# A change to a kernel

A Trainium2 kernel in raw Bass. Each change is traced through the code before it is run; then its result is given, and at the end why.

## The inputs

The reference program's inputs, by name, type and shape:

~~~text
x: float32 [16, 128, 256]
ctx_1024: float32 [16, 128, 256]
mask_BxS2_bf0: bool [16, 128]
L0_attn_ln1_g: float32 [256]
L0_attn_ln1_b: float32 [256]
L0_attn_w_qkv: float32 [256, 768]
L0_attn_b_qkv: float32 [768]
L0_attn_w_out: float32 [256, 256]
L0_attn_b_out: float32 [256]
L0_attn_ln2_g: float32 [256]
L0_attn_ln2_b: float32 [256]
L0_attn_w1: float32 [256, 1024]
L0_attn_b1: float32 [1024]
L0_attn_w2: float32 [1024, 256]
L0_attn_b2: float32 [256]
L0_xattn_Wq: float32 [256, 256]
L0_xattn_bq: float32 [256]
L0_xattn_Wk: float32 [256, 256]
L0_xattn_bk: float32 [256]
L0_xattn_Wv: float32 [256, 256]
L0_xattn_bv: float32 [256]
L0_xattn_Wo: float32 [256, 256]
L0_xattn_bo: float32 [256]
L0_ffn_norm1_w: float32 [256]
L0_ffn_norm2_w: float32 [256]
L0_ffn_wq: float32 [256, 256]
L0_ffn_wk: float32 [256, 256]
L0_ffn_wv: float32 [256, 256]
L0_ffn_wo: float32 [256, 256]
L0_ffn_router_w: float32 [256, 8]
L0_ffn_sh_gate: float32 [256, 512]
L0_ffn_sh_up: float32 [256, 512]
L0_ffn_sh_down: float32 [512, 256]
L0_ffn_e_gate: float32 [8, 256, 512]
L0_ffn_e_up: float32 [8, 256, 512]
L0_ffn_e_down: float32 [8, 512, 256]
L1_attn_WQ: float32 [16, 16, 256]
L1_attn_WK: float32 [16, 16, 256]
L1_attn_WV: float32 [16, 16, 256]
L1_attn_WO: float32 [256, 256]
L1_attn_gamma: float32 [256]
L1_attn_beta: float32 [256]
L1_xattn_Wq: float32 [256, 256]
L1_xattn_bq: float32 [256]
L1_xattn_Wk: float32 [256, 256]
L1_xattn_bk: float32 [256]
L1_xattn_Wv: float32 [256, 256]
L1_xattn_bv: float32 [256]
L1_xattn_Wo: float32 [256, 256]
L1_xattn_bo: float32 [256]
L1_ffn_gate_w: float32 [16, 256]
L1_ffn_gate_b: float32 [16]
L1_ffn_We1: float32 [16, 256, 128]
L1_ffn_be1: float32 [16, 128]
L1_ffn_We2: float32 [16, 128, 256]
L1_ffn_be2: float32 [16, 256]
L1_ffn_We3: float32 [16, 256, 128]
L1_ffn_be3: float32 [16, 128]
L1_ffn_ws1: float32 [256, 256]
L1_ffn_bs1: float32 [256]
L1_ffn_ws2: float32 [256, 256]
L1_ffn_bs2: float32 [256]
L1_ffn_ws3: float32 [256, 256]
L1_ffn_bs3: float32 [256]
~~~

## The kernel

This version passes the check below. Parts that the changes do not touch are left out, as marked.

~~~python
import numpy as np
import concourse.bass as bass
from concourse import mybir
from contextlib import ExitStack
P = 128
D = 256
KC = D // P
NT = 16
H = 16
HD = D // H
HB = 4
NG = H // HB
VW = 32
HC = P // HD
# ... lines 15 to 18 left out
ATT0, XATT0, ATT1, RET, XATT1 = range(5)
CROSS = (XATT0, XATT1)
ROTARY = (XATT0, RET)
TWO_NORMS = (ATT0, ATT1)
BRANCH = (ATT0, ATT1)
OUT_BIAS = (ATT0, XATT0, XATT1)
MLP, MOE0, MOE1 = range(3)
F_EXPERTS = {MLP: 2, MOE0: 1, MOE1: 2}
# ... lines 27 to 35 left out
GROUPS, GT = 4, 4
# ... lines 37 to 40 left out
C_ID, C_CAUSAL, C_BAND, C_HEAD, C_IOTA, C_CLAMP, C_ZKEYS = 0, 128, 256, 384, 392, 408, 409
# ... lines 42 to 86 left out
class Tile:
    def __init__(self, l, t, p):
        self.l, self.t, self.p = l, t, p
    def back(self, d):
        if isinstance(self.t, int) and self.t < d:
            return Tile(self.l - 1, self.t - d + NT, (self.p + d) % 2) if self.l else None
        return Tile(self.l, self.t - d, (self.p + d) % 2)
# ... lines 94 to 96 left out
PER_TILE = {"scores_out": (NG,) * 5, "p_sub": (NG, NG, NG, 0, NG), "probs": (NG, NG, NG, 0, NG),
            "pT_out": (NG, NG, NG, 0, NG), "pT_sb": (NG, NG, NG, 0, NG), "ret_sb": (0, 0, 0, NG, 0),
            "dve_ln": (2, 1, 1, 1, 1), "dve_sm": (2 * NG, NG, NG, 0, NG),
            "dve_o": (2, 1, 1, 4, 1), "pool_r": (2, 1, 2, 1, 1), "pool_m": (0, 3, 0, 3, 0)}
def increments(name, l):
    if name in PER_TILE:
        return PER_TILE[name][l]
    return int(l in SOME.get(name, range(5)))
def reached(name, tile, k=None):
    per = increments(name, tile.l)
    base = sum(increments(name, l) * NT for l in range(tile.l))
    return tile.t * per + (base + (per if k is None else k))
def build(nc, A):
# ... lines 110 to 113 left out
    with ctx:
# ... lines 115 to 187 left out
        with ExitStack() as shared:
# ... lines 189 to 196 left out
            km = at_attention("km", [P, KC, HC, P])
            qk = at_attention("qk", [P, 2, 2 * KC, P])
# ... lines 199 to 227 left out
        probs = probs_all[:].rearrange("p (g h k) -> p g h k", g=NG, h=HB)
        probsT = probsT_all[:].rearrange("p (g h k) -> p g h k", g=NG, h=HB)
        ps = ctx.enter_context(nc.psum_tensor("ps", [P, 8, 512], f32))
        B_O, B_T, B_QK, B_V = 4, 5, 6, 7
        ident = const[:, C_ID:C_ID + P]
        head_mask = const[:, C_HEAD:C_HEAD + HC]
# ... lines 234 to 238 left out
        S = {}
# ... lines 240 to 243 left out
        for name in ("var1 rstd1 u_norm var2 rstd2 v_norm base_sb uT_out hT_sb qk_out v_out qk_sb swapped km_sb va_sb "
                     "scores_out p_sub probs pT_out pT_sb ret_sb pv_out zero_exp o_norm oT_out oT_sb y_out x_done "
                     "sum_sb sum_out ctx_in0 ctx_in1 pad_mask pad_in gn_var gn_rstd zmax_sb gn_eps dve_ln dve_sm dve_o pool_r pool_m "
# ... lines 247 to 250 left out
        def wait(eng, name, tile, k=None):
            if tile is not None:
                eng.wait_ge(S[name], reached(name, tile, k))
# ... lines 254 to 257 left out
        def n_reached(name, f, t, k=None):
            per = {"dve_n": 1}.get(name, 1)
            layers = {"lg_out": (MOE0, MOE1), "lg_sb": (MOE0, MOE1)}.get(name, (MLP, MOE0, MOE1))
            return t * per + NT * per * sum(1 for g in layers if g < f) + (per if k is None else k)
        def pipeline(eng, layers, step):
# ... lines 263 to 274 stand in the diff
            def written_out(a, b):
                for s in range(a, b):
                    step({d: (s + d, (s + d) % 2) for d in range(-1, 3) if 0 <= s + d < NT})
            written_out(-2, 2)
            if in_full:
                written_out(2, 14)
            else:
                with eng.Fori(0, 6) as i:
                    for j in range(2):
                        step({d: (i * 2 + (2 + j + d), (2 + j + d) % 2) for d in range(-1, 3)})
# ... lines 285 to 287 left out
        def experts(eng, f, body):
            n, first = F_EXPERTS[f], 2 if f == MOE1 else 1
            for e in range(first):
                body(e, e % 2)
            pairs_ = (n - first - 1) // 2
            if pairs_ > 1:
                with eng.Fori(0, pairs_) as i:
                    for j in range(2):
                        body(i * 2 + (first + j), (first + j) % 2)
            else:
                pairs_ = 0
            for e in range(first + 2 * pairs_, n):
# ... lines 300 to 314 left out
        back_dram = {f: nc.dram_tensor("back_of_%d" % f, (2 * NT * P if f == MOE0 else F_TILES[f] * P, D), f32, kind="Internal").ap() for f in ROUTED}
        def before(f):
            return sum(F_EXPERTS[g] for g in range(f))
        def buffer(f, p):
            return (before(f) + p) % 2
# ... lines 320 to 323 left out
        def weights_reached(f, e):
            return e + (before(f) + 1)
        def units(name, f, e, g, k):
# ... lines 327 to 331 left out
            base = sum(per(fl) * F_EXPERTS[fl] * GROUPS for fl in range(f))
            return e * (per(f) * GROUPS) + (base + per(f) * g + k)
        def tiles_of(l, t):
            return Tile(l, t, t % 2)
        def at_tile(t):
            return bass.ds(t, 1)
        def output(tile):
            return ps[:, B_V, D:2 * D] if tile.l == RET else ps[:, B_QK, 0:D]
# ... lines 340 to 344 left out
        def _(sp):
# ... lines 346 to 361 left out
            def load_tiles(f):
                def load(j):
# ... lines 364 to 366 left out
                    elif j == 0 or f == MOE1 and j < 4:
# ... lines 368 to 376 left out
            def load_results(f):
                for b in range(BUFS):
                    sp.wait_ge(S["y_out%d" % b], 16 * rounds(f, F_TILES[f], b))
                back = back_dram[f].rearrange("(k t p) d -> p k t d", k=2, p=P)
                for g in range(GROUPS):
                    if g >= 2:
                        sp.wait_ge(S["combined"], (g - 1) * GT)
                    for k in range(2):
                        sp.dma_start(y_back[:, g % 2, k], back[:, k, g * GT:(g + 1) * GT]).then_inc(S["back_in%d" % (g % 2)], 16)
# ... lines 386 to 390 left out
            def load_experts(f):
                def load(e, p):
                    if isinstance(e, int) and e == 0:
                        wait(sp, "x_done", tiles_of(LAST[f], NT - 1))
                    else:
                        sp.wait_ge(S["w_lo_sb"], weights_reached(f, e - 1))
                    src = A["w_f%d" % f]
                    src = src[e] if isinstance(e, int) else src[bass.ds(e, 1)].rearrange("a p n -> (a p) n")
                    sp.dma_start(w_raw[:, 0:f_cols(f)], src).then_inc(S["w_raw_in"], 16)
# ... lines 400 to 406 left out
            def load_ctx(layers):
                def step(at):
                    if 2 in at and at[2].l in CROSS:
                        wait(sp, "v_out", at[2].back(2))
                        src = A["ctxT"][at[2].t] if isinstance(at[2].t, int) else \
                            A["ctxT"][bass.ds(at[2].t, 1)].rearrange("a p n -> (a p) n")
                        sp.dma_start(ctxT[:, at[2].p].rearrange("p c k -> p (c k)"), src).then_inc(S["ctx_in%d" % at[2].p], 16)
                pipeline(sp, layers, step)
# ... lines 415 to 420 left out
            load_attention(RET)
            load_attention(XATT1)
            load_ctx((RET, XATT1))
# ... lines 424 to 431 left out
        def _(pool):
# ... lines 433 to 441 left out
            def tables():
                nc.gpsimd.iota(iota_u[:], [[1, P]], base=0, channel_multiplier=0).then_inc(S["tokens_sb"], 1)
                nc.gpsimd.iota(nth_u[:], [[1, 1]], base=1, channel_multiplier=1).then_inc(S["tokens_sb"], 1)
# ... lines 445 to 498 left out
            def inverse_root(tile, which, p):
                var_, eps = ("var1", 1e-5) if which == 0 else ("var2", 1e-6 if tile.l == ATT1 else 1e-5)
                wait_apart(pool, (var_, reached(var_, tile)))
                nc.gpsimd.tensor_scalar(eps_sum[:, p], mv[:, p, 1:2], eps, None, ALU.add).then_inc(S["pool_r"], 1)
                wait(pool, "pool_r", tile, which + 1)
                nc.gpsimd.tensor_tensor(rstd[:, p, which:which + 1], eps_sum[:, p], half_neg[:, 0:1],
                                        ALU.pow).then_inc(S["rstd1" if which == 0 else "rstd2"], 1)
            def rotation(l):
                return const[:, C_ROT:C_DECAY].rearrange("p (l s m k) -> p l s m k", l=2, s=2, m=2 * KC)[:, ROTARY.index(l)]
            def cosines(tile):
                if tile.l in ROTARY:
                    wait(pool, "qk_sb", tile)
                    nc.gpsimd.tensor_tensor(qk_cos[:], qk[:, tile.p], rotation(tile.l)[:, 0], ALU.mult).then_inc(S["pool_m"], 1)
            def keys(tile):
                p = tile.p
                if tile.l in ROTARY:
                    r = rotation(tile.l)
                    wait(pool, "swapped", tile)
                    nc.gpsimd.tensor_tensor(qk_swap[:], qk_swap[:], r[:, 1], ALU.mult).then_inc(S["pool_m"], 1)
                    wait(pool, "pool_m", tile, 2)
                    nc.gpsimd.tensor_tensor(qk[:, p], qk_cos[:], qk_swap[:], ALU.add).then_inc(S["pool_m"], 1)
                if tile.l == XATT0:
                    two = tile.back(2)
                    if two is not None:
                        wait_apart(pool, ("scores_out", reached("scores_out", two)))
                    nc.gpsimd.tensor_copy(pad_bf[:, p:p + 1], pad_u8[:, at_tile(tile.t), :]).then_inc(S["pad_in"], 1)
                    wait_apart(pool, ("pad_in", reached("pad_in", tile)))
                    nc.gpsimd.tensor_scalar(pad_bf[:, p], pad_bf[:, p], -BIG, None, ALU.mult).then_inc(S["pad_mask"], 1)
            def base(tile):
                if tile.l == RET:
                    return
                t = at_tile(tile.t)
                if tile.l == ATT0 and isinstance(tile.t, int) and tile.t == 0:
                    pool.wait_ge(S["rows_in"], 16)
                wait_apart(pool, ("u_norm", reached("u_norm", tile)))
                dst = r_all if tile.l in BRANCH else x_all
                src = u[:, tile.p:tile.p + 1] if tile.l in BRANCH else x_all[:, t]
                if tile.l == ATT1:
                    nc.gpsimd.tensor_copy(dst[:, t], src).then_inc(S["base_sb"], 1)
                else:
                    b = {ATT0: "bo0", XATT0: "xbo", XATT1: "ybo"}[tile.l]
                    nc.gpsimd.tensor_tensor(dst[:, t], src, row(b).unsqueeze(1), ALU.add).then_inc(S["base_sb"], 1)
# ... lines 541 to 546 stand in the diff
                    nc.gpsimd.tensor_scalar(gn[:, tile.p, 1], gn[:, tile.p, 0], 1.0 / HD, 1e-5, ALU.mult,
# ... lines 548 to 560 stand in the diff
                        t, p = at[2]
                        wait_apart(pool, ("n_var", n_reached("n_var", f, t)))
                        per, eps = (1.0 / D, 1e-6) if f == MOE0 else (1.0, 1e-5)
                        nc.gpsimd.tensor_scalar(eps_sum[:, p], mv[:, p, 1:2], per, eps, ALU.mult,
                                                ALU.add).then_inc(S["pool_n"], 1)
                        pool.wait_ge(S["pool_n"], n_reached("pool_n", f, t))
                        nc.gpsimd.tensor_tensor(rstd[:, p, 0:1], eps_sum[:, p], half_neg[:, 0:1], ALU.pow).then_inc(S["n_rstd"], 1)
                wait(pool, "x_done", tiles_of(LAST[f], NT - 1))
                norm_pipeline(pool, step)
# ... lines 570 to 584 left out
            pipeline(pool, (ATT0,), step)
# ... lines 586 to 589 left out
            pipeline(pool, (XATT0, ATT1), step)
# ... lines 591 to 593 left out
            pipeline(pool, (RET, XATT1), step)
# ... lines 595 to 600 left out
        def _(pe):
            mm, tr = nc.tensor.matmul, nc.tensor.transpose
            def scores(tile, groups):
                p, last = tile.p, tile.back(1)
                mask = {ATT0: mask_bf[:, 0:1], XATT0: pad_bf[:, p:p + 1], XATT1: mask_bf[:, 1:2]}.get(tile.l)
                stationary = KC if tile.l == RET else 0
                for g in groups:
                    if g == 0:
                        wait(pe, "km_sb", tile)
                        if tile.l == XATT0:
                            wait(pe, "pad_mask", tile)
                    if last is not None:
                        wait(pe, "ret_sb" if last.l == RET else "pT_sb", last, g + 1)
                    c, j = g // 2, HB * (g % 2)
                    if mask is not None:
                        mm(ps[:, g, :].rearrange("p (h k) -> p h k", h=HB), id_bf[:], mask.to_broadcast([P, HB, P]),
                           start=True, stop=False)
                    mm(ps[:, g, :], qk[:, p, stationary + c, :], km[:, c, j:j + HB, :].rearrange("p h k -> p (h k)"),
                       start=mask is None, stop=True).then_inc(S["scores_out"], 1)
            def turn_in(tile):
                wait(pe, "v_norm" if tile.l in TWO_NORMS else "u_norm", tile)
                wait(pe, "hT_sb", tile.back(1))
                wait(pe, "oT_sb", tile.back(4))
                src = v if tile.l in TWO_NORMS else u
                for c in range(KC):
                    last = tr(ps[:, B_T, c * P:(c + 1) * P], src[:, tile.p, c * P:(c + 1) * P], ident)
# ... lines 627 to 634 stand in the diff
                for c in range(KC):
                    last = tr(ps[:, B_T, D + c * P:D + (c + 1) * P], o[:, tile.p, c * P:(c + 1) * P], ident)
                last.then_inc(S["oT_out"], 1)
            def last_of(tile):
                return tiles_of({ATT0: ATT0, XATT0: ATT1, ATT1: ATT1}.get(tile.l, XATT1), NT - 1)
            def project(tile):
# ... lines 641 to 644 left out
                wait(pe, "hT_sb", tile)
                if tile.l in CROSS:
                    pe.wait_ge(S["ctx_in%d" % p], (tile.t - p) * 8 + 16 + 16 * (NT // 2) * CROSS.index(tile.l))
                wait(pe, "qk_sb", tile.back(1))
                if tile.back(3) is not None and tile.back(3).l != RET:
                    wait(pe, "x_done", tile.back(3))
                kv = ctxT if tile.l in CROSS else hT
                for m in range(2 * KC):
                    for c in range(KC):
                        src = hT if m < KC else kv
                        last = mm(ps[:, B_QK, m * P:(m + 1) * P], w[:, c, m * P:(m + 1) * P], src[:, p, c, :],
                                  start=(c == 0), stop=(c == KC - 1))
                last.then_inc(S["qk_out"], 1)
            def project_values(tile):
# ... lines 659 to 661 left out
                wait(pe, "va_sb", tile.back(1))
                if tile.back(3) is not None and tile.back(3).l == RET:
                    wait(pe, "x_done", tile.back(3))
                for c in range(KC):
                    last = mm(ps[:, B_V, 0:D], kv[:, p, c, :], w[:, c, 2 * D:3 * D], start=(c == 0), stop=(c == KC - 1))
                last.then_inc(S["v_out"], 1)
            def out_project(tile, at):
# ... lines 669 to 675 stand in the diff
                    wait(pe, "x_done", tile.back(1))
                for c in range(KC):
                    last = mm(output(tile), oT[:, tile.p, c, :], w[:, c, :], start=(c == 0), stop=(c == KC - 1))
                last.then_inc(S["y_out"], 1)
            def turn_probs(tile, g):
                if tile.l != RET:
# ... lines 682 to 685 left out
            def weigh_values(tile, g):
                if g == 0:
                    wait(pe, "va_sb", tile)
                    last = tile.back(1)
                    if last is not None and last.l == RET:
# ... lines 691 to 693 left out
                wait(pe, "ret_sb" if tile.l == RET else "pT_sb", tile, g + 1)
# ... lines 695 to 697 left out
                if g == NG - 1:
                    last.then_inc(S["pv_out"], 1)
            def turn_sums(tile):
                wait(pe, "sum_sb", tile)
                for g in range(NG):
# ... lines 703 to 717 stand in the diff
                if 2 in at:
# ... lines 719 to 730 stand in the diff
                    weigh_values(now, 1)
                    turn_probs(now, 3)
                if 1 in at:
                    project_values(at[1])
# ... lines 735 to 743 stand in the diff
                        t, p = at[0]
                        pe.wait_ge(S["n_norm"], n_reached("n_norm", f, t))
                        if not isinstance(t, int) or t >= 2:
                            pe.wait_ge(S["n_sb"], n_reached("n_sb", f, t - 2))
                        src = v[:, p] if f == MLP else row_of[:, t]
                        for c in range(KC):
                            last = tr(ps[:, (B_T, B_QK)[p], c * P:(c + 1) * P], src[:, c * P:(c + 1) * P], ident)
                        last.then_inc(S["n_out"], 1)
                    if -1 in at and f != MLP:
                        t, p = at[-1]
                        w = router[:, :, 0:8] if f == MOE0 else router[:, :, 8:24]
                        pe.wait_ge(S["n_sb"], n_reached("n_sb", f, t))
                        for c in range(KC):
                            last = mm(logits(f)[:, at_tile(t)].rearrange("p a e -> p (a e)"), hT[:, p, c, :], w[:, c, :], start=(c == 0), stop=(c == KC - 1))
                        last.then_inc(S["lg_out"], 1)
                wait(pe, "x_done", tiles_of(LAST[f], NT - 1))
                norm_pipeline(pe, step, in_full=f != MLP)
            def feed_forward(f):
                n = F_CHUNKS[f]
                def three(out, parts, first, last):
                    for k, (a, b) in enumerate(parts):
                        ins = mm(out, a, b, start=first and k == 0, stop=last and k == 2)
# ... lines 766 to 796 left out
                def body(e, p):
                    for g in range(GROUPS):
# ... lines 799 to 803 left out
                        elif not (isinstance(e, int) and e == 0):
# ... lines 805 to 871 left out
            def tile_down(f, at):
                n = F_CHUNKS[f]
                w, first = w_tile(f, at.w), 2 * KC * n * P
# ... lines 875 to 877 left out
                for fc in range(n):
                    last = mm(ps[:, 4 + at.two, 0:D], h_in[:, at.two, fc * P:(fc + 1) * P],
                              w[:, first + fc * D:first + (fc + 1) * D], start=fc == 0, stop=fc == n - 1)
                last.then_inc(S["t_down"], 1)
            def tiles(f):
                n, lag = F_TILES[f], LAG[f]
                def step(i, k):
                    whole = not isinstance(i, int)
                    if whole or k + 1 < n:
                        tile_turn(f, Slots(f, i, k + 1))
                    if whole or k < n:
                        tile_up(f, Slots(f, i, k))
                    if whole or k >= lag:
                        tile_down(f, Slots(f, i, k - lag))
# ... lines 892 to 897 left out
                for k in range(1, body):
                    step(0, k)
                rounds_ = (n - body) // body
                with pe.Fori(0, rounds_) as i:
                    for k in range(body, 2 * body):
                        step(i, k)
                for k in range((rounds_ + 1) * body, n + lag):
                    step(0, k)
            pe.wait_ge(S["const_in"], 32)
            pe.wait_ge(S["setup"], 7)
            pipeline(pe, (ATT0,), step)
# ... lines 909 to 911 left out
            pipeline(pe, (XATT0, ATT1), step)
# ... lines 913 to 915 left out
            pipeline(pe, (RET, XATT1), step)
# ... lines 917 to 920 left out
        def _(act):
            def copy(dst, src, scale=None, bias=None):
                if scale is None and bias is None:
                    return nc.scalar.activation(dst, src, ACT.Copy)
                return nc.scalar.activation(dst, src, ACT.Identity, scale=1.0 if scale is None else scale,
                                            bias=0.0 if bias is None else bias)
            def exp(tile, g):
                if tile.l != RET:
                    wait(act, "p_sub", tile, g + 1)
                    nc.scalar.activation(probs[:, g], probs[:, g], ACT.Exp, scale=HD ** -0.5).then_inc(S["probs"], 1)
            def exp_zero_keys(tile):
                if tile.l == ATT0:
                    wait(act, "zmax_sb", tile)
                    nc.scalar.activation(den[:, tile.p], zmax[:, tile.p], ACT.Exp, scale=HD ** -0.5).then_inc(S["zero_exp"], 1)
# ... lines 935 to 942 stand in the diff
                    last = copy(hT[:, p].rearrange("p c k -> p (c k)"), ps[:, B_T, 0:D])
                else:
                    for c in range(KC):
                        last = copy(hT[:, p, c], ps[:, B_T, c * P:(c + 1) * P], vec(gain, c), shift and vec(shift, c))
                last.then_inc(S["hT_sb"], 1)
            def turn_out(tile):
                p = tile.p
                wait(act, "oT_out", tile)
                wait(act, "y_out", tile.back(2))
                if tile.l == RET:
                    for c in range(KC):
                        last = copy(oT[:, p, c], ps[:, B_T, D + c * P:D + (c + 1) * P], vec("gamma", c), vec("beta", c))
                else:
                    last = copy(oT[:, p].rearrange("p c k -> p (c k)"), ps[:, B_T, D:2 * D])
                last.then_inc(S["oT_sb"], 1)
            def queries_keys(tile):
                p = tile.p
                wait(act, "qk_out", tile)
                wait(act, "scores_out", tile.back(2))
                wait(act, "km_sb", tile.back(2))
                names = {ATT0: ("bq0", "bk0"), XATT0: ("xbq", "xbk"), XATT1: ("ybq", "ybk")}.get(tile.l)
                if names is None:
                    last = copy(qk[:, p].rearrange("p c k -> p (c k)"), ps[:, B_QK, :])
                else:
# ... lines 967 to 972 stand in the diff
                    wait(act, "pT_out", tile, g + 1)
                    if g == 0:
                        wait(act, "pv_out", last)
                    copy(probsT[:, g].rearrange("p h k -> p (h k)"), ps[:, g, :]).then_inc(S["pT_sb"], 1)
            def weighed(tile):
                wait(act, "pv_out", tile)
# ... lines 979 to 1009 stand in the diff
                    if 0 in at:
                        t, p = at[0]
                        act.wait_ge(S["n_out"], n_reached("n_out", f, t))
                        if not isinstance(t, int) or t >= 2:
                            act.wait_ge(S["fT_sb"], n_reached("fT_sb", f, t - 2))
                            if f != MLP:
                                act.wait_ge(S["lg_out"], n_reached("lg_out", f, t - 2))
                        if f == MOE1:
                            last = copy(hT[:, p].rearrange("p c k -> p (c k)"), ps[:, (B_T, B_QK)[p], 0:D])
                        else:
                            for c in range(KC):
                                last = copy(hT[:, p, c], ps[:, (B_T, B_QK)[p], c * P:(c + 1) * P], vec("ln2_g" if f == MLP else "n2_w", c),
                                            vec("ln2_b", c) if f == MLP else None)
                        last.then_inc(S["n_sb"], 1)
                        act.wait_ge(S["n_sb"], n_reached("n_sb", f, t))
                        copy(fT_hi[:, at_tile(t)], hT[:, p:p + 1]).then_inc(S["fT_hi_sb"], 1)
                norm_pipeline(act, step, lambda: high_weights(f, 0, 0, 0, 1))
# ... lines 1027 to 1036 left out
            def nth_of_slots(f):
                act.wait_ge(S["tile_hot"], f - MLP)
                n = F_TILES[f]
                copy(tile_in[:, :, 0:n], slot_tile[:, :, 0:n], nth[:]).then_inc(S["tile_nth"], 1)
# ... lines 1041 to 1044 left out
            def biases():
                act.wait_ge(S["combT_out"], 1)
                for q in range(4):
                    copy(combT[:, 4 * q:4 * q + 4].rearrange("p t k -> p (t k)"), ps[0:16, q, :]).then_inc(S["combT_sb"], 1)
                for q in range(NT // 2):
# ... lines 1050 to 1054 left out
                    copy(bias_sum[:, q % 4].rearrange("p t d -> p (t d)"), ps[:, 4 + q % 4, :]).then_inc(S["bias_sb"], 1)
            def high_weights(f, e, p, piece, pieces):
                b, n = buffer(f, p), f_cols(f)
                if piece == 0:
                    act.wait_ge(S["w_raw_in"], e * 16 + 16 * (before(f) + 1))
                    if not isinstance(e, int) or e >= 2:
                        act.wait_ge(S["down_out"], units("down_out", f, e - 2, GROUPS - 1, GT))
                    if f != MOE0:
                        k = F_CHUNKS[f] * (1 if f == MLP else 2)
                        copy(f_bias[:, b, 0:k], w_raw[:, n - k:n]).then_inc(S["f_bias_sb"], 1)
                step_ = n // pieces
                last = copy(high(b, piece * step_, step_), w_raw[:, piece * step_:(piece + 1) * step_])
                if piece == pieces - 1:
                    last.then_inc(S["w_hi_sb"], 1)
            def feed_forward(f):
                n = F_CHUNKS[f]
                def body(e, p):
                    last_expert = isinstance(e, int) and e == F_EXPERTS[f] - 1
                    for g in range(GROUPS):
                        for fc in range(n):
                            q = g * n + fc
                            act.wait_ge(S["gate_out"], units("gate_out", f, e, g, fc + 1))
                            src = ps[:, q % 2, :]
# ... lines 1078 to 1082 left out
                            if f == MLP:
                                nc.scalar.activation(h_tmp[:, q % 2, :], src, ACT.Gelu, bias=bias).then_inc(S["act_done"], 1)
                                act.wait_ge(S["act_done"], units("act_done", f, e, g, fc + 1))
                            else:
                                nc.scalar.activation(act_sb[:, q % 2, :], src, ACT.Silu,
# ... lines 1088 to 1092 left out
                            copy(hid_hi[:, g % 2, fc], h_tmp[:, q % 2, :]).then_inc(S["hi_done"], 1)
# ... lines 1094 to 1103 left out
            def tile_turned(f, j):
# ... lines 1105 to 1107 left out
                if f == MOE1:
                    last = copy(rowT[:, j % 2].rearrange("p c k -> p (c k)"), ps[:, 6 + j % 2, 0:D])
                else:
                    for c in range(KC):
                        last = copy(rowT[:, j % 2, c], ps[:, 6 + j % 2, c * P:(c + 1) * P], vec("n2_w", c))
# ... lines 1113 to 1135 left out
            pipeline(act, (ATT0,), step)
            norm_stage(MLP)
            feed_forward(MLP)
            pipeline(act, (XATT0, ATT1), step)
# ... lines 1140 to 1142 left out
            pipeline(act, (RET, XATT1), step)
# ... lines 1144 to 1147 left out
        def _(dve):
            tt, ts, stt = nc.vector.tensor_tensor, nc.vector.tensor_scalar, nc.vector.scalar_tensor_tensor
            def moments(x, p, done, own, value):
                nc.vector.bn_stats(stats[:, p], x).then_inc(S[own], 1)
                wait_apart(dve, (own, value))
                nc.vector.bn_aggr(mv[:, p], stats[:, p]).then_inc(S[done], 1)
            def variance(tile):
                l, t = tile.l, tile.t
                if l == ATT0 and isinstance(t, int):
                    if t in (0, 4):
                        dve.wait_ge(S["x_in%d" % (t // 4)], 16)
                    if t == 5:
                        dve.wait_ge(S["x_in2"], 16)
                        dve.wait_ge(S["x_in3"], 16)
                if l in (ATT1, XATT1):
                    wait(dve, "x_done", Tile(l - 1, t, tile.p))
                moments(x_tile(t), tile.p, "var1", "dve_ln", reached("dve_ln", tile, 1))
# ... lines 1165 to 1168 left out
            def normalise(tile):
                p, two = tile.p, tile.back(2)
                wait(dve, "rstd1", tile)
                if two is not None:
                    wait(dve, "uT_out", two)
                    if two.l != RET:
                        wait(dve, "base_sb", two)
                ts(u[:, p], x_tile(tile.t), mv[:, p, 0:1], rstd[:, p, 0:1], ALU.subtract, ALU.mult).then_inc(S["u_norm"], 1)
            def second_variance(tile):
# ... lines 1178 to 1181 left out
                elif tile.l == ATT1:
                    nc.vector.tensor_tensor_reduce(v[:, p], u[:, p], u[:, p], 1.0 / D, 0.0, ALU.mult, ALU.add,
                                                   mv[:, p, 1:2]).then_inc(S["var2"], 1)
            def second_norm(tile):
                p = tile.p
                if tile.l in TWO_NORMS:
# ... lines 1188 to 1192 left out
            def shift(tile, g):
                p = tile.p
                bank = ps[:, g, :].rearrange("p (h k) -> p h k", h=HB)
                wait(dve, "scores_out", tile, g + 1)
                if tile.l == RET:
                    if g == 0:
                        wait(dve, "pv_out", tile.back(1))
                    tt(probsT[:, g], bank, const[:, C_DECAY + g * GN:C_DECAY + (g + 1) * GN].rearrange("p (h k) -> p h k", h=HB),
                       ALU.mult).then_inc(S["ret_sb"], 1)
                    return
                m = negmax[:, p, g * HB:(g + 1) * HB]
                k = 2 if tile.l == ATT0 else 1
                nc.vector.tensor_reduce(m, bank, AX.X, ALU.max, negate=True).then_inc(S["dve_sm"], 1)
                wait(dve, "dve_sm", tile, k * g + 1)
                if tile.l == ATT0:
                    ts(m, m, const[:, C_CLAMP:C_CLAMP + 1], None, ALU.min).then_inc(S["dve_sm"], 1)
                    wait(dve, "dve_sm", tile, k * g + 2)
                last = tile.back(1)
                if last is not None and last.l != RET:
                    wait(dve, "pT_out", last, g + 1)
                tt(probs[:, g], bank, m.unsqueeze(2).to_broadcast([P, HB, P]), ALU.add).then_inc(S["p_sub"], 1)
            def zero_keys(tile):
                if tile.l == ATT0:
                    wait(dve, "zero_exp", tile.back(2))
                    ts(zmax[:, tile.p], negmax[:, tile.p], 0.0, None, ALU.min).then_inc(S["zmax_sb"], 1)
            def values(tile):
                p = tile.p
                if tile.l == ATT0 and isinstance(tile.t, int) and tile.t == 0:
                    dve.wait_ge(S["rows_in"], 16)
                wait(dve, "v_out", tile)
                wait(dve, "pv_out", tile.back(2))
                dst = va[:, p, :, 0:HD]
                src = ps[:, B_V, 0:D].rearrange("p (h d) -> p h d", h=H)
                b = {ATT0: "bv0", XATT0: "xbv", XATT1: "ybv"}.get(tile.l)
                if b is None:
                    nc.vector.tensor_copy(dst, src).then_inc(S["va_sb"], 1)
                else:
                    tt(dst, src, row(b).rearrange("p (h d) -> p h d", h=H), ALU.add).then_inc(S["va_sb"], 1)
            def swap(tile):
                if tile.l in ROTARY:
                    prev = tile.back(1)
                    free = [("pool_m", reached("pool_m", prev, 3))] if prev is not None and prev.l in ROTARY else []
# ... lines 1235 to 1245 stand in the diff
            def attended(tile):
                p = tile.p
                O = ps[:, B_O, 0:H * VW].rearrange("p (h d) -> p h d", h=H)
                oh = o[:, p].rearrange("p (h d) -> p h d", h=H)
                wait(dve, "sum_out", tile)
                wait(dve, "oT_out", tile.back(2))
# ... lines 1252 to 1254 left out
                if tile.l == RET:
# ... lines 1256 to 1273 left out
            def head_norm(tile):
                if tile.l == RET:
                    oh = o[:, tile.p].rearrange("p (h d) -> p h d", h=H)
                    wait(dve, "gn_rstd", tile)
                    tt(oh, oh, gn[:, tile.p, 2].unsqueeze(2).to_broadcast([P, H, HD]), ALU.mult).then_inc(S["o_norm"], 1)
            def residual(tile):
                dst = (r_tile if tile.l in BRANCH else x_tile)(tile.t)
                wait(dve, "y_out", tile)
# ... lines 1282 to 1308 stand in the diff
                    shift(now, 0)
                    shift(now, 1)
                if out:
                    attended(out)
                if now:
                    shift(now, 2)
                if now:
                    shift(now, 3)
# ... lines 1317 to 1323 stand in the diff
                if 3 in at:
                    normalise(at[3])
                    if at[3].l in TWO_NORMS:
                        second_variance(at[3])
                if 1 in at:
                    values(at[1])
                if 3 in at:
                    second_norm(at[3])
            def norm_stage(f):
                def step(at):
                    src = x_tile if f == MOE1 else r_tile
                    if 0 in at:
# ... lines 1336 to 1341 left out
                        if f == MOE0:
                            ins = ts(dst, src(t), rstd[:, p, 0:1], None, ALU.mult)
                        else:
                            ins = ts(dst, src(t), mv[:, p, 0:1], rstd[:, p, 0:1], ALU.subtract, ALU.mult)
                        ins.then_inc(S["n_norm"], 1)
                        if f != MOE1:
                            tt(x_tile(t), x_tile(t), src(t), ALU.add).then_inc(S["gate_p" if f == MLP else "n_base"], 1)
                    if 2 in at:
                        t, p = at[2]
                        if f == MOE0:
                            if not (isinstance(t, int) and t == 0):
                                dve.wait_ge(S["n_var"], n_reached("n_var", f, t - 1))
                            tt(gsq[:], src(t), src(t), ALU.mult).then_inc(S["n_sq"], 1)
                            dve.wait_ge(S["n_sq"], t + 1)
                            nc.vector.tensor_reduce(mv[:, p, 1:2], gsq[:], AX.X, ALU.add).then_inc(S["n_var"], 1)
                        else:
                            moments(src(t), p, "n_var", "dve_n", (f // 2) * NT + t + 1)
# ... lines 1359 to 1366 left out
                wait(dve, "x_done", tiles_of(LAST[f], NT - 1))
                norm_pipeline(dve, step)
# ... lines 1369 to 1405 left out
            def place(f, first, second):
                n = F_ROUTED[f]
                padded = lambda a, at: a[:, FRONT - at:FRONT - at + NT, 0:n]
                link(tt(padded(chosen, 0), first, second, ALU.add))
                src = chosen
                for i in range(4):
                    dst = sums[:, i % 2]
                    ins = tt(padded(dst, 0), padded(src, 0), padded(src, 1 << i), ALU.add)
                    if i < 3:
                        link(ins)
                    src = dst
# ... lines 1417 to 1420 left out
            def slots(f, step_):
# ... lines 1422 to 1424 left out
                if step_ == 0:
# ... lines 1426 to 1433 left out
                    for i in range(3 if f == MOE0 else 4):
                        src, dst = ends[:, i % 2], ends[:, 1 - i % 2]
                        link(tt(dst[:, FRONT:FRONT + n], src[:, FRONT:FRONT + n], src[:, FRONT - (1 << i):FRONT - (1 << i) + n], ALU.add))
# ... lines 1437 to 1644 left out
def kernel(**inputs):
# ... lines 1646 to 1687 left out
    A = {k[3:]: nc.dram_tensor(k, v.shape, mybir.dt.from_np(v.dtype), kind="ExternalInput").ap() for k, v in arrays.items()}
    A["out"] = nc.dram_tensor("out_0", (NT, P, D), mybir.dt.float32, kind="ExternalOutput").ap()
# ... lines 1690 to 1692 left out
~~~

## The check

Each version is built for the chip and then run in the instruction-level simulator with its race detector on. The run must end, and the outputs must be finite and agree with the reference within bounds. A version can fail by a data race, a semaphore race, a deadlock, NaN or inf, wrong values, a read of memory that it has not written, or a refusal by the build. The simulator fills memory that was never written with NaN and refuses most reads of bytes that still belong to an earlier tile.

## Change 1, to the kernel above

~~~diff
--- before.py
+++ after.py
@@ -263,12 +263,12 @@
             first, end = NT * layers[0], NT * (layers[-1] + 1)
             def written_out(a, b):
                 for s in range(a, b):
-                    step({d: Tile((s + d) // NT, (s + d) % NT, (s + d) % 2) for d in range(-1, 4) if first <= s + d < end})
+                    step({d: Tile((s + d) // NT, (s + d) % NT, (s + d) % 2) for d in range(-2, 4) if first <= s + d < end})
             for l in layers:
                 written_out(NT * l - 3 if l == layers[0] else NT * l, NT * l + 3)
                 with eng.Fori(0, 5) as i:
                     for j in range(2):
-                        step({d: Tile(l, i * 2 + (3 + j + d), (3 + j + d) % 2) for d in range(-1, 4)})
+                        step({d: Tile(l, i * 2 + (3 + j + d), (3 + j + d) % 2) for d in range(-2, 4)})
                 written_out(NT * l + 13, NT * (l + 1))
             written_out(end, end + 1)
         def norm_pipeline(eng, step, near_end=None, in_full=False):
@@ -541,6 +541,13 @@
             def step(at):
                 if 1 in at:
                     cosines(at[1])
+                if 1 in at:
+                    keys(at[1])
+                if 3 in at:
+                    inverse_root(at[3], 0, at[3].p)
+                    if at[3].l in TWO_NORMS:
+                        inverse_root(at[3], 1, at[3].p)
+                    base(at[3])
                 if -1 in at and at[-1].l == RET:
                     tile = at[-1]
                     wait_apart(pool, ("gn_var", reached("gn_var", tile)))
@@ -548,13 +555,6 @@
                                             ALU.add).then_inc(S["gn_eps"], 1)
                     wait(pool, "gn_eps", tile)
                     nc.gpsimd.tensor_tensor(gn[:, tile.p, 2], gn[:, tile.p, 1], half_neg[:], ALU.pow).then_inc(S["gn_rstd"], 1)
-                if 1 in at:
-                    keys(at[1])
-                if 3 in at:
-                    inverse_root(at[3], 0, at[3].p)
-                    if at[3].l in TWO_NORMS:
-                        inverse_root(at[3], 1, at[3].p)
-                    base(at[3])
             def norm_stage(f):
                 def step(at):
                     if 2 in at:
@@ -627,8 +627,10 @@
                 last.then_inc(S["uT_out"], 1)
             def turn_out(tile, at):
                 wait(pe, "o_norm", tile)
-                if 2 in at and tile.l == RET:
-                    wait(pe, "hT_sb", at[2])
+                if tile.l == RET:
+                    wait(pe, "hT_sb", at[1])
+                elif tile.back(1) is not None and tile.back(1).l == RET:
+                    wait(pe, "oT_sb", tile.back(1))
                 if 2 not in at:
                     wait(pe, "hT_sb", last_of(tile))
                     wait(pe, "oT_sb", tile.back(1))
@@ -669,7 +671,7 @@
                 w = w_of[tile.l % 2][:, W_O:W_COLS].rearrange("p (c n) -> p c n", c=KC)
                 wait(pe, "oT_sb", tile)
                 if tile.l == RET:
-                    wait(pe, "va_sb", at[1])
+                    wait(pe, "va_sb", at[0])
                 else:
                     wait(pe, "qk_sb", at[1] if 1 in at else last_of(tile))
                 if 1 not in at:
@@ -703,15 +705,20 @@
                     last = tr(ps[:, B_O, g * P:(g + 1) * P], sumT[:, g * P:(g + 1) * P], ident)
                 last.then_inc(S["sum_out"], 1)
             def step(at):
-                now, out = at.get(0), at.get(-1)
+                now, out, late = at.get(0), at.get(-1), at.get(-2)
+                if out and out.l == RET:
+                    done = None
+                else:
+                    done = out
+                if late and late.l != RET:
+                    late = None
                 if 1 in at:
                     project(at[1])
-                late = out is not None and out.l == RET
-                if late:
-                    turn_sums(out)
                 if now:
                     scores(now, (0, 1))
-                if out and not late:
+                if late:
+                    turn_out(late, at)
+                if out:
                     turn_sums(out)
                 if now:
                     scores(now, (2, 3))
@@ -719,12 +726,14 @@
                     turn_in(at[2])
                 if now:
                     turn_probs(now, 0)
-                if out and not late:
-                    turn_out(out, at)
+                if late:
+                    out_project(late, at)
+                if done:
+                    turn_out(done, at)
                 if now:
                     turn_probs(now, 1)
-                if out and not late:
-                    out_project(out, at)
+                if done:
+                    out_project(done, at)
                 if now:
                     weigh_values(now, 0)
                     turn_probs(now, 2)
@@ -735,9 +744,6 @@
                 if now:
                     weigh_values(now, 2)
                     weigh_values(now, 3)
-                if late:
-                    turn_out(out, at)
-                    out_project(out, at)
             def norm_stage(f):
                 def step(at):
                     if 0 in at:
@@ -935,8 +941,10 @@
             def turn_in(tile):
                 p = tile.p
                 wait(act, "uT_out", tile)
-                if tile.back(3) is not None and tile.back(3).l != RET:
-                    wait(act, "oT_out", tile.back(3))
+                before = tile.back(3)
+                if before is not None and before.l == RET:
+                    before = tile.back(4)
+                wait(act, "oT_out", before)
                 wait(act, "v_out", tile.back(2))
                 gain, shift = {ATT0: ("ln1_g", "ln1_b"), ATT1: ("n1_w", None)}.get(tile.l, (None, None))
                 if gain is None:
@@ -967,6 +975,12 @@
                     for m in range(2 * KC):
                         last = copy(qk[:, p, m], ps[:, B_QK, m * P:(m + 1) * P], None, vec(names[m // KC], m % KC))
                 last.then_inc(S["qk_sb"], 1)
+            def spread_queries(tile):
+                wait(act, "pool_m", tile, 3)
+                wait(act, "scores_out", tile.back(1))
+                for j in range(HC):
+                    last = copy(km[:, :, j, :], qk[:, tile.p, 0:KC], head_mask[:, j:j + 1])
+                last.then_inc(S["km_sb"], 1)
             def turned_probs(tile, g):
                 if tile.l != RET:
                     last = tile.back(1)
@@ -979,31 +993,29 @@
                 wait(act, "sum_out", tile.back(1))
                 copy(sumT[:], ps[:, B_O, :]).then_inc(S["sum_sb"], 1)
             def step(at):
-                now = at.get(0)
+                now, out, late = at.get(0), at.get(-1), at.get(-2)
                 if 1 in at:
                     queries_keys(at[1])
+                if late and late.l == RET:
+                    turn_out(late)
                 if now:
                     exp(now, 0)
                     exp(now, 1)
-                late = -1 in at and at[-1].l == RET
-                if late and 2 in at:
-                    turn_in(at[2])
-                if -1 in at and not late:
-                    turn_out(at[-1])
+                if out and out.l != RET:
+                    turn_out(out)
                 if now:
                     turned_probs(now, 0)
                     exp(now, 2)
                     turned_probs(now, 1)
                     exp(now, 3)
-                if 2 in at and not late:
+                if 2 in at:
                     turn_in(at[2])
+                if 1 in at and at[1].l == RET:
+                    spread_queries(at[1])
                 if now:
                     exp_zero_keys(now)
                     turned_probs(now, 2)
                     turned_probs(now, 3)
-                if late:
-                    turn_out(at[-1])
-                if now:
                     weighed(now)
             def norm_stage(f):
                 def step(at):
@@ -1235,11 +1247,13 @@
                     wait_apart(dve, ("qk_sb", reached("qk_sb", tile)), *free)
                     nc.vector.stream_shuffle(qk_swap[:], qk[:, tile.p], [i ^ 1 for i in range(32)]).then_inc(S["swapped"], 1)
             def keys(tile):
+                if tile.l == RET:
+                    return
                 if tile.l in ROTARY:
                     wait(dve, "pool_m", tile, 3)
                 wait(dve, "qk_sb", tile)
                 wait(dve, "scores_out", tile.back(1))
-                src = qk[:, tile.p, 0:KC] if tile.l == RET else qk[:, tile.p, KC:2 * KC]
+                src = qk[:, tile.p, KC:2 * KC]
                 for j in range(HC):
                     last = ts(km[:, :, j, :], src, head_mask[:, j:j + 1], None, ALU.mult)
                 last.then_inc(S["km_sb"], 1)
@@ -1282,27 +1296,12 @@
                 if tile.l != RET:
                     wait(dve, "base_sb", tile)
                 tt(dst, output(tile), dst, ALU.add).then_inc(S["x_done"], 1)
-            def late_step(at, now, out):
-                attended(out)
-                if 1 in at:
-                    swap(at[1])
-                if now:
-                    for g in range(NG):
-                        shift(now, g)
-                if 3 in at:
-                    variance(at[3])
-                head_norm(out)
-                if 1 in at:
-                    values(at[1])
-                    keys(at[1])
-                residual(out)
-                if 3 in at:
-                    normalise(at[3])
             def step(at):
-                now, out = at.get(0), at.get(-1)
-                if out and out.l == RET:
-                    late_step(at, now, out)
-                    return
+                now, out, late = at.get(0), at.get(-1), at.get(-2)
+                if late and late.l == RET:
+                    head_norm(late)
+                else:
+                    late = None
                 if 1 in at:
                     swap(at[1])
                 if now:
@@ -1317,7 +1316,9 @@
                     zero_keys(now)
                 if 3 in at:
                     variance(at[3])
-                if out:
+                if late:
+                    residual(late)
+                if out and out.l != RET:
                     residual(out)
                 if 1 in at:
                     keys(at[1])
~~~

### Trace

1. The diff, hunk by hunk.
- `pipeline`: each step also carries distance -2.
- Pool `step`: `keys`, `inverse_root` and `base` move ahead of the `gn_rstd` block.
- PE `turn_out`: RET waits `hT_sb` of `at[1]`; a tile after RET waits `oT_sb` of its predecessor (bank B_T=5).
- PE `out_project`: RET waits `va_sb` of `at[0]` (bank B_V=7).
- PE `step`: RET's `turn_out`/`out_project` run at -2; `turn_sums` follows `scores(0,1)`.
- ACT `turn_in`: waits `oT_out` of back(3), or of back(4) when back(3) is RET.
- ACT `spread_queries`: ACT builds `km` for RET. ACT `step` is reordered.
- DVE: `keys` returns for RET, `late_step` goes, and `head_norm` and `residual` of RET run at -2.

2. Range. Pipeline (RET, XATT1) covers positions 48..79. RET's last tile 63 is at -2 when s=65, a written-out step, so all 16 tiles finish. The end step s=80 leaves tile 79 without a -2 turn, but only RET works at -2. In the RET loop s=51..60; late t = 2i+1+j runs 1..10, with 13..15 written out at s=63..65 and 11, 12 at s=61, 62. `at[1]` and `at[0]` exist through s=65. In earlier pipelines `late.l != RET` gives None.

3. Does a symbolic back go below zero? ACT `turn_out` waits `y_out` for `tile.back(2)`: at s=51, t = 1-2 = -1 in layer RET. `reached` gives -1 + 48 + 1 = 48, which is ATT1's tile 15, the right tile. `turn_in`'s back(4) starts at 5-4 = 1.

4. B_T. Step 50 has late=48. PE `turn_out(48)` writes columns 256..511 after `hT_sb` of 51, so ACT's read of the lower half, from step 49, is over. PE `turn_in(52)` then writes the lower half; its existing `wait(pe, "oT_sb", tile.back(4))` is tile 48, so ACT has left the upper half. ACT `turn_in(52)`: back(3)=49 is RET, so it waits `oT_out` of 48. Does `turn_out(49)` overwrite upper data still unread? `turn_in(52)` already waited for `oT_sb` of 48.

5. Handover, s=65: late=63, out=64, at2=67. PE runs `turn_out(63)`, `turn_sums(64)`, `turn_in(67)` (waits `oT_sb` 63), `out_project(63)`, `turn_out(64)` (waits `oT_sb` 63), `out_project(64)`. ACT runs `turn_out(63)`, exps, `turn_out(64)`, then `turn_in(67)`, whose back(3)=64 is not RET, so it waits `oT_out` of 64. The order of `oT_out`, `oT_sb`, `y_out` is 63 then 64. DVE has `head_norm(63)` before `attended(64)`, and `residual(63)` before `residual(64)`, so `o_norm` and `x_done` keep tile order too.

6. B_V. `out_project(late)` writes columns 256..511 before `project_values(at1)`; the last DVE read was `values(at0)` in the previous step, and the new wait is `va_sb` of `at[0]`. Does DVE's `residual(late)` meet PE's next write? `project_values` waits `x_done` of `tile.back(3)`; at1 minus 3 is -2, exactly late. For s=65 that is 63. B_QK after RET: `project(67)` at s=66 waits `x_done` of 64. Closed.

7. `o` and `gn`. `attended(out)` waits `oT_out` of back(2), so it writes an `o` parity already transposed; late has the other parity. `gn[:, p, 2]` of late is read by `head_norm`; Pool's next write of that parity waits `gn_var` of a tile two later, which DVE produces after that `head_norm`. `head_norm` sees Pool's result through `gn_rstd`. The inside of `attended` is partly left out, but its body is unchanged.

8. `km`. `spread_queries(at1)` waits `pool_m` at 3 (the rotated `qk` written) and `scores_out` of back(1) (all four reads of old `km`). Shapes: `km[:, :, j, :]` is [128, 2, 128], as is `qk[:, p, 0:KC]`. Scale is a [128,1] column of `const` with bias 0.0, a form `copy` already uses with `vec(gain, c)` and no shift; the Trainium skill says an ACTIVATE takes a per-partition scale, and both operands are in SBUF. Is `qk` overwritten too soon? `queries_keys` waits `scores_out` and `km_sb` of back(2), and `km_sb` follows Pool's add.

9. Two engines now increment `km_sb`. ACT's first, for 48, comes after `scores_out` of 47, which follows `km_sb` 47. DVE's first, for 64, comes after `scores_out` of 63, which follows `km_sb` 63. The increments are totally ordered, so no wait is met by either of two; `km` writes are ordered the same way. `swap` keeps its own `pool_m` wait, so dropping `keys` on DVE does not free `qk_swap` early.

10. Deadlock, middle step s=55. PE runs `project(56)`, then `scores(55, 0..1)`, which need `km_sb` 55 from ACT's step 54. `turn_out(53)` needs `o_norm` 53: first on DVE, needing `gn_rstd` 53, which Pool computes at the end of step 54 from `gn_var` of DVE's step 54. Pool's earlier work in step 54 needs `swapped` 55, `var1` 57 and, for XATT1, `u_norm`, all from DVE step 54, none of which wait on that `gn_rstd`. ACT `turn_out(53)` follows; `turn_sums(54)` needs `sum_sb` from ACT step 54; `scores(2,3)`; `turn_in(57)`; `out_project(53)`. DVE: shifts 0,1, `attended(54)` after `turn_sums`, shifts 2,3, variance, `residual(53)` after `out_project`. ACT `turn_in(57)`, then `spread_queries(56)` needs all `scores_out` 55, already issued before `turn_in` on PE, and Pool's step-55 keys. No cycle.

11. One guard is unseen: `weigh_values` for `last.l == RET` (lines 691 to 693). A separate RET branch exists there; what it waits on is not printed. A wait on `o_norm` of out would now stall, as `head_norm` comes a step later, yet nothing printed shows that. It stays the residual risk.

12. Pool. `cosines` is followed by `keys`, which waits `swapped` and `pool_m` 2 before adding, so the removed gap is not needed. `eps_sum` and `rstd` keep their order. `gn_eps` has its own wait.

13. Forecast: the riskiest new access is PE's transpose of RET into B_T beside ACT's read of the lower half. It is closed by `wait(pe, "hT_sb", at[1])` and, in the other direction, by `oT_sb` of back(4) in `turn_in`. No printed line yields a failure; the version is expected to pass.

Verdict before the run: it passes the check (chance of passing: 83 in 100).

### Result

The version passed the check. It also gave the right result on a Trainium2 chip.

## Why change 1 passed

A near version failed with a data race:

~~~text
PsumBankConflict: PSUM bank conflict (core 0): PE WRITE(ps) and the earlier DVE READ(ps) both use PSUM bank 7, partitions 0-31, and nothing orders them: the earlier instruction is DVE instruction #2083 and engine PE is only synchronized with DVE instructions through #2080.
Prior Instruction I-15432 : DVE TensorTensor wait:S[y_out]>=64 out=[dt.float32@x_all_set+3840:[[4096, 128], [1, 256]]] in=[dt.float32@ps_set+3840:[[4096, 128], [1, 256]], dt.float32@x_all_set+3840:[[4096, 128], [1, 256]]] op=AluOpType.add  update:S[x_done]++1
[cut]
~~~

From that version to this one:

~~~diff
--- before.py
+++ after.py
@@ -727,4 +727,6 @@
                 if now:
                     turn_probs(now, 0)
+                if late:
+                    out_project(late, at)
                 if done:
                     turn_out(done, at)
@@ -738,6 +740,4 @@
                     weigh_values(now, 1)
                     turn_probs(now, 3)
-                if late:
-                    out_project(late, at)
                 if 1 in at:
                     project_values(at[1])
~~~

The place that could most easily break is the handover at s=65, where PE projects RET's last tile, 63, at distance -2 and XATT1's first, 64, at -1. Both end in `last.then_inc(S["y_out"], 1)`, and `residual` waits only for a count. The version keeps tile order: `out_project(late, at)` stands before `turn_out(done, at)` and `out_project(done, at)`, and DVE runs `residual(late)` before `residual(out)`. So the count 64 means tile 63 is written.

The near version had `out_project(late, at)` after `out_project(done, at)`. Its message shows a DVE add with `wait:S[y_out]>=64`, reading `ps_set+3840` = 7*512 + 256, RET's half of bank 7, and `x_all_set+3840` = tile 15 of RET, that is tile 63. There tile 64's matmul makes the 64th increment, so the add may read bank 7 before PE writes tile 63 into it. The message does not name the PE instruction; it is likely `out_project(63)`, since `project_values(66)` waits for `x_done` of tile 63.

The rule comes from the code: counting waits that go tile by tile, each for its own tile's count, stand for their tiles only if increments come in tile order. The message and the Trainium skill's PSUM page agree that two engines in one bank and quadrant must be ordered. The near version's values were not run to an end.

The trace in hindsight. The forecast was right. Step 5 decided it: "The order of `oT_out`, `oT_sb`, `y_out` is 63 then 64" is the property whose loss broke the near version, and it matches the order of calls in PE's `step`. Step 6 adds the other half, `project_values(66)` waiting for `x_done` of 63. Step 13 picked bank B_T as riskiest, while the near version failed in bank 7. Step 11 rested on left-out lines in `weigh_values`, and step 7 partly on those in `attended`; the pass settles both doubts for the simulator, and the run on the chip gave the right result there.

To carry over. When a change gives one kind of tile a longer lag in a pipeline, check at the step where the kinds meet that every counting semaphore they share is still incremented in tile order, because a wait for a count cannot tell whose increment met it.
